# Graph layer: edge messages, grouped attention, MLP and layer norm

A Trainium2 kernel in Tile, and a series of changes to it. Each change is traced through the code, then its result is given.

The fast path walks 128 blocks of 1024 edges: it gathers source rows into `xs`, multiplies edge attributes by `we` into `pe` PSUM tiles, adds and applies Relu into `msg`, and sums by destination with one-hot matmuls into `pw` and then `l2`, which is added to the node chunk's `xT`. Between blocks, `Work` interleaves generators for 16 chunks of 512 nodes: `attention_front`, `attention_back` (softmax over groups of 32 nodes) and `dense`. In the block loop the tensor engine follows the code's order throughout; the vector and scalar engines do so until block `NV`. Tags with fixed buffer counts (`at` 3, `pe` 2, `pw` 1) share PSUM, and semaphores generated from tracked reads and writes order the engines. A general path runs under `tc.If(wide > 0)`.

## The inputs

The reference program's inputs, by name, type and shape:

~~~text
x: float32 [8192, 256]
src: int32 [131072]
dst: int32 [131072]
edge_attr_64: float32 [131072, 64]
L0_gnn_w_e: float32 [64, 256]
L0_gnn_b_e: float32 [256]
L0_gnn_w1: float32 [256, 256]
L0_gnn_b1: float32 [256]
L0_gnn_w2: float32 [256, 256]
L0_gnn_b2: float32 [256]
L0_gnn_bn1_g: float32 [256]
L0_gnn_bn1_b: float32 [256]
L0_gnn_in_w: float32 [768, 256]
L0_gnn_in_b: float32 [768]
L0_gnn_out_w: float32 [256, 256]
L0_gnn_out_b: float32 [256]
L0_gnn_bn2_g: float32 [256]
L0_gnn_bn2_b: float32 [256]
L0_gnn_m_w1: float32 [256, 512]
L0_gnn_m_b1: float32 [512]
L0_gnn_m_w2: float32 [512, 256]
L0_gnn_m_b2: float32 [256]
L0_gnn_bn3_g: float32 [256]
L0_gnn_bn3_b: float32 [256]
~~~

## The kernel

This version passes the check below. Parts that the changes do not touch are left out, as marked.

~~~python
from contextlib import ExitStack
import concourse.bass as bass
import concourse.tile as tile
from concourse import mybir
from concourse.bass import ds
from concourse.masks import make_identity
from concourse._compat import with_exitstack
FP = mybir.dt.float32
I32 = mybir.dt.int32
AF = mybir.ActivationFunctionType
ALU = mybir.AluOpType
AX = mybir.AxisListType
PSUM = bass.MemoryType.PSUM
DRAM = bass.MemoryType.DRAM
PE = mybir.EngineType.PE
P = 128
N, C, E, ED, H, NPG = 8192, 256, 131072, 64, 4, 32
DH = C // H
KC = C // P
BE = 1024
NB = E // BE
NH = 4
WN = P // NH
TJ = BE // NH // P
TB = NH * TJ
QR = 32
EQ = P // QR
NPB = N // NB
WB = 160
WL = 48
CH = 512
NCH = N // CH
BPC = NB // NCH
TN = CH // P
GT = P // NPG
NX = 20
ND = 2
NV = 26
TAIL = 104
SPLIT = 122
AGG_ROWS = N + 2 * P
AHEAD = 10.0
LATE = 12.0
TAIL_LATE = 10.6
TE = 1
RS = 1.0 / (1.0 + 1e-5) ** 0.5
LN_EPS = 1e-5
REST = -1.0
PAUSE = -2.0
def slack(b):
    p = min(max(0.5, b / NB), (b + 1) / NB) if b < NB // 2 else max(min(0.5, (b + 1) / NB), b / NB)
    return min(WL, -8 * (-(2 + 2 * WL * (p * (1 - p)) ** 0.5) // 8))
SLACK = [int(slack(b)) for b in range(NB)]
def first_node(b):
    return b * NPB - SLACK[b]
def window(b):
    return NPB + 2 * SLACK[b]
VECS = ["b1", "b2", "bn1_g", "bn1_b", "in_b", "out_b", "bn2_g", "bn2_b", "m_b1", "m_b2", "bn3_g", "bn3_b"]
@with_exitstack
def gnn_kernel(ctx: ExitStack, tc: tile.TileContext, x, src, dst, edge_attr, w, out):
    nc = tc.nc
    const = ctx.enter_context(tc.tile_pool(name="const", bufs=1))
    dram = ctx.enter_context(tc.tile_pool(name="dram", bufs=1, space=DRAM))
    srcd = const.tile([P, ND * NH, TJ], I32, name="srcd")
    for b in range(ND):
        for m in range(EQ):
            (nc.sync, nc.scalar)[m % 2].dma_start(
                srcd[m * QR : (m + 1) * QR, b * NH : (b + 1) * NH, :],
                src[b * BE : (b + 1) * BE].rearrange("(g j r m) -> m r g j", j=TJ, r=QR, m=EQ)[m],
            )
    ident = const.tile([P, P], FP, name="ident")
    make_identity(nc, ident)
    iota_n = const.tile([P, WB], FP, name="iota_n")
    nc.gpsimd.iota(iota_n, pattern=[[1, WB]], base=0, channel_multiplier=0, allow_small_or_imprecise_dtypes=True)
    iota_p = const.tile([P, 1], FP, name="iota_p")
    nc.gpsimd.iota(iota_p, pattern=[[0, 1]], base=0, channel_multiplier=1, allow_small_or_imprecise_dtypes=True)
    eps_t = const.tile([P, 1], FP, name="eps_t")
    nc.vector.memset(eps_t, LN_EPS)
    sel = const.tile([P, P], FP, name="sel")
    nc.vector.memset(sel, 0.0)
    for h in range(2):
        nc.vector.memset(sel[h * ED : h * ED + 1, :], 1.0)
    xb = dram.tile([N, C], FP, name="xb")
    agg = dram.tile([AGG_ROWS, C], FP, name="agg")
    srci = const.tile([P, NB, TB], I32, name="srci")
    rel = const.tile([P, NB, TB], FP, name="rel")
    wrow = const.tile([P, NB], FP, name="wrow")
    width = const.tile([1, 1], I32, name="width")
    we = const.tile([P, C], FP, name="we")
    be = const.tile([P, C], FP, name="be")
    w1 = const.tile([P, KC, C], FP, name="w1")
    w2 = const.tile([P, KC, C], FP, name="w2")
    mw1 = const.tile([P, KC, 2 * C], FP, name="mw1")
    mw2 = const.tile([P, 2 * KC, C], FP, name="mw2")
    inT = const.tile([P, KC, 3 * C], FP, name="inT")
    outT = const.tile([P, KC, C], FP, name="outT")
    nrows = sum(w[v].shape[0] // P for v in VECS)
    vec = const.tile([P, nrows], FP, name="vec")
    col = {}
    r = 0
    for v in VECS:
        n = w[v].shape[0] // P
        col[v] = (r, n)
        r += n
    def v_(name, i=0, n=1):
        return vec[:, col[name][0] + i : col[name][0] + i + n]
    bd = const.tile([P, TN, H, GT, NPG], FP, name="bd")
    s1 = const.tile([P, KC], FP, name="s1")
    s2 = const.tile([P, KC], FP, name="s2")
    s3 = const.tile([P, KC], FP, name="s3")
    s12 = const.tile([P, KC], FP, name="s12")
    cA = const.tile([P, KC], FP, name="cA")
    c3 = const.tile([P, KC], FP, name="c3")
    diag = const.tile([P, KC, P], FP, name="diag")
    c3row = const.tile([P, C], FP, name="c3row")
    fast = ExitStack()
    epool = fast.enter_context(tc.tile_pool(name="edge", bufs=1))
    npool = fast.enter_context(tc.tile_pool(name="node", bufs=1))
    pps = fast.enter_context(tc.tile_pool(name="fast_ps", bufs=1, space=PSUM))
    def bank():
        return pps.tile([P, CH], FP, name="at", tag="at", bufs=3)
    def bank2():
        return pps.tile([P, 2, CH], FP, name="pe", tag="pe", bufs=2)
    xs_of, fetches, marks, mark_at = {}, [], [], [0.0, 0]
    def matmul(ps, *args, **kw):
        ins = nc.tensor.matmul(ps, *args, **kw).ins
        if marks and marks[-1][1] is ps.tensor:
            marks.pop()
        marks.append([mark_at[0], ps.tensor, ins])
    def begin(t, spread=0.0):
        new = marks[mark_at[1] :]
        for i, mark in enumerate(new):
            mark[0] += spread * (i + 1) / len(new)
        mark_at[:] = [t, len(marks)]
    def hold_fetches():
        i = 0
        for n, fetch in enumerate(fetches):
            if n:
                tc.add_manual_dep(
# ... lines 140 to 144 left out
            if i:
                tc.add_manual_dep(
# ... lines 147 to 149 left out
    def gather(b):
        xs = epool.tile([P, NH, TJ, C], FP, name="xs", tag="xs", bufs=4)
# ... lines 152 to 164 left out
    def load_edges(b):
        ea = ea_of[b] = epool.tile([P, QR + NH * EQ * ED], FP, name="ea", tag="ea", bufs=2)
        for j in range(TJ):
            for i in range(ED // QR):
                p0, c0 = j * ED + i * QR, (1 - i) * QR
                nc.sync.dma_start(
                    ea[p0 : p0 + QR, c0 : c0 + NH * EQ * ED].rearrange("r (g d) -> r g d", g=NH),
                    edge_attr[b * BE : (b + 1) * BE, :].rearrange("(g j r m) d -> j r g (m d)", j=TJ, r=QR, m=EQ)[j],
                )
# ... lines 174 to 176 left out
    def between():
        for do in spots:
            do()
    def edge_transpose(b):
        ea = ea_of.pop(b)
        eaT = eaT_of[b] = epool.tile([P, NH * EQ, QR], FP, name="eaT", tag="eaT", bufs=2)
        nc.vector.transpose(eaT, ea[:, QR:].rearrange("p (g d) -> p g d", d=ED)[:, :, :QR])
    pe_of, msg_of, oh_of, pw_of, newest = {}, {}, {}, {}, {}
    def edge_products(b, pairs=range(0, NH, 2)):
        eaT = eaT_of[b].rearrange("p (h m) r -> p h (m r)", h=NH)
        for h in pairs:
            pe = bank2().rearrange("p i (u c) -> p i u c", u=2)
            half = [slice(i * ED, (i + 1) * ED) for i in range(2)]
            if b < NX:
                for i, rows in enumerate(half):
                    matmul(
                        pe[:, i], sel[rows, :], be[rows, None, :].to_broadcast([ED, 2, C]), start=True, stop=False, skip_group_check=True
                    )
            for u in range(2):
                for i, rows in enumerate(half):
                    matmul(
                        pe[:, i, u, :], eaT[rows, h + u], we[rows, :], start=(b >= NX), stop=True, skip_group_check=True
                    )
            pe_of[b, h] = pe
    def next_edges(b):
        if b < NB:
            edge_transpose(b)
        if b + 2 < NB:
            load_edges(b + 2)
    def edge_messages(b, pairs=range(0, NH, 2), of_pair=range(2)):
        xs = xs_of[b]
        if b not in msg_of:
            msg_of[b] = epool.tile([P, NH, TJ, C], FP, name="msg", tag="msg", bufs=3)
        msg = msg_of[b]
        n = 2 if b < NB - 1 else 1
        for h in pairs:
            pe = pe_of[b, h]
            for u in of_pair[::n]:
                hs = slice(h + u, h + u + n)
                for js in [slice(0, TJ)] if n == 2 or h + u < NH - 1 else [slice(j, j + 1) for j in range(TJ)]:
                    nc.vector.tensor_add(
                        msg[:, hs, js].rearrange("p u i c -> p i u c"), pe[:, js, u : u + n, :],
                        xs[:, hs, js].rearrange("p u i c -> p i u c"),
                    )
                    nc.scalar.activation(msg[:, hs, js], msg[:, hs, js], AF.Relu)
        between()
    def edge_hot(b):
        oh = oh_of[b] = epool.tile([P, TB, WN], FP, name="oh", tag="oh", bufs=2)
        for t0 in range(0, TB, TB // 2):
            ts = slice(t0, t0 + TB // 2)
            nc.vector.tensor_tensor(
                oh[:, ts],
                iota_n[:, None, :WN].to_broadcast([P, TB // 2, WN]),
                rel[:, b, ts, None].to_broadcast([P, TB // 2, WN]),
                ALU.is_equal,
            )
    def group_sums(pw, i, b, turns):
        for h, j in turns:
            matmul(
                pw[h * WN : (h + 1) * WN, i, :], oh_of[b][:, h * TJ + j, :], msg_of[b][:, h, j, :],
                start=(j == 0), stop=(j == TJ - 1), skip_group_check=True,
            )
    def some_sums(b, turns):
        if b not in pw_of:
            pw_of[b] = pps.tile([P, 2, C], FP, name="pw", tag="pw", bufs=1)
        group_sums(pw_of[b], 0, b, turns)
    def edge_sums(blocks):
        n = len(blocks)
        pw = pw_of.pop(blocks[0], None)
        if pw is None:
            pw = pps.tile([P, 2, C], FP, name="pw", tag="pw", bufs=1)
            for i, b in enumerate(blocks):
                group_sums(pw, i, b, [(h, j) for j in range(TJ) for h in range(NH)])
        ws = epool.tile([P, 2, C], FP, name="ws", tag="ws", bufs=2)
        newest["ws"] = nc.scalar.copy(ws[:, :n], pw[:, :n]).ins
        oh2 = epool.tile([P, 2, WB], FP, name="oh2", tag="oh2")
        for i, b in enumerate(blocks):
            wn = window(b)
            nc.vector.tensor_scalar(oh2[:, i, :wn], iota_n[:, :wn], wrow[:, b : b + 1], None, ALU.is_equal)
        return blocks, ws, oh2
    def edge_place(blocks, ws, oh2):
        l2 = pps.tile([P, KC, C], FP, name="l2", tag="pw", bufs=1)
        last = len(blocks) - 1
        n = first_node(blocks[0])
        for i, b in enumerate(blocks):
            at, wn = first_node(b) - n, window(b)
            for k in range(KC):
                matmul(
                    l2[:, k, at : at + wn], ws[:, i, k * P : (k + 1) * P], oh2[:, i, :wn],
                    start=(i == 0 and k == 0), stop=(i == last), skip_group_check=True,
                )
        end = max(first_node(b) + window(b) for b in blocks)
        for c in range(max(n, 0) // CH, (min(end, N) - 1) // CH + 1):
            assert chunk[c]["v"]
            a, z = max(n, c * CH), min(end, (c + 1) * CH)
            xT = chunk[c]["xT"][:, :, a - c * CH : z - c * CH]
            newest["xT"] = nc.vector.tensor_add(xT, l2[:, :, a - n : z - n], xT).ins
    chunk = [{} for _ in range(NCH)]
    stated = [True]
    def load_nodes(n0, st, pool):
        xn = st["xn"] = pool.tile([P, TN, C], FP, name="xn", tag="xn", bufs=4)
        nc.sync.dma_start(xn, x[ds(n0, CH), :].rearrange("(t p) c -> p t c", p=P))
    with tc.tile_pool(name="setup", bufs=1) as sp:
        srci_r = npool.tile([P, BE], I32, name="srci_r", tag="y")
        nc.sync.dma_start(srci_r, src.rearrange("(s e) -> s e", s=NB))
        load_edges(0)
        dsti_r = npool.tile([P, BE], I32, name="dsti_r", tag="h1")
# ... lines 284 to 288 left out
        in_r = npool.tile([P, 3 * KC, C], FP, name="in_r", tag="m1")
        out_r = npool.tile([P, KC, C], FP, name="out_r", tag="vn")
        vec_r = npool.tile([nrows, P], FP, name="vec_r", tag="pr")
# ... lines 292 to 298 left out
        srcf = npool.tile([P, NH * TJ, EQ, QR], FP, name="srcf", tag="zT")
        nc.vector.tensor_copy(srcf, srci_r.rearrange("s (t r m) -> s t m r", r=QR, m=EQ))
        for h in range(NH):
            ps = bank()[:, : TJ * NB].rearrange("p (j s) -> p j s", j=TJ)
            for j in range(TJ):
                nc.tensor.transpose(ps[:, j, :], srcf[:, h * TJ + j].rearrange("s m r -> s (m r)"), ident)
            nc.vector.tensor_copy(srci[:, :, h * TJ : (h + 1) * TJ].rearrange("p s j -> p j s"), ps)
        for b in range(2):
            edge_transpose(b)
            load_edges(b + 2)
        edge_products(0)
        next_edges(2)
        edge_messages(0)
        nc.vector.memset(bd, 0.0)
        def turned(rows, cols, no):
            for o in range(no):
                ps = bank()[:, : KC * P].rearrange("p (k n) -> p k n", k=KC)
                for k in range(KC):
                    nc.tensor.transpose(ps[:, k, :], rows[:, o, k * P : (k + 1) * P], ident)
                nc.scalar.copy(cols[:, :, o * P : (o + 1) * P], ps)
        turned(in_r, inT, 3 * KC)
        ps = bank()[:, :nrows]
        nc.tensor.transpose(ps, vec_r, ident[:nrows, :nrows])
        nc.vector.tensor_copy(vec, ps)
        for s, g in ((s1, "bn1_g"), (s2, "bn2_g"), (s3, "bn3_g")):
            nc.vector.tensor_scalar(s, v_(g, 0, KC), RS, None, ALU.mult)
        nc.vector.tensor_add(s12, s1, s2)
        t1 = sp.tile([P, KC], FP, name="t1")
        t2 = sp.tile([P, KC], FP, name="t2")
        nc.vector.tensor_mul(t1, s1, v_("b2", 0, KC))
        nc.vector.tensor_mul(t2, s2, v_("out_b", 0, KC))
        nc.vector.tensor_add(t1, t1, v_("bn1_b", 0, KC))
        nc.vector.tensor_add(t2, t2, v_("bn2_b", 0, KC))
        nc.vector.tensor_add(cA, t1, t2)
        t3 = sp.tile([P, KC], FP, name="t3")
        nc.vector.tensor_mul(t3, s3, v_("m_b2", 0, KC))
        nc.vector.tensor_add(c3, t3, v_("bn3_b", 0, KC))
        turned(out_r, outT, KC)
        dstf = npool.tile([P, NH * TJ, EQ, QR], FP, name="dstf", tag="oT")
        nc.vector.tensor_copy(dstf, dsti_r.rearrange("s (t r m) -> s t m r", r=QR, m=EQ))
        dst3 = dstf.rearrange("s (h j) m r -> s h (j m r)", j=TJ)
        lo = sp.tile([P, NH], FP, name="lo")
        hi = sp.tile([P, NH], FP, name="hi")
# ... lines 342 to 350 left out
        base = sp.tile([P, 1], FP, name="base")
        top = sp.tile([P, 1], FP, name="top")
        wide_by = sp.tile([P, 1], FP, name="wide_by")
# ... lines 354 to 364 left out
        over = sp.tile([P, 3, NH], FP, name="over")
# ... lines 366 to 370 left out
        worst = sp.tile([P, 1], FP, name="worst")
        nc.vector.tensor_reduce(worst, over.rearrange("p a h -> p (a h)"), AX.X, ALU.max)
        lo2 = npool.tile([P, NH, WN], FP, name="lo2", tag="qk")
        nc.vector.tensor_copy(lo2, lo[:, :, None].to_broadcast([P, NH, WN]))
        iota_w = sp.tile([P, 1], FP, name="iota_w")
        nc.vector.tensor_copy(iota_w, iota_p)
        for h in range(1, NH):
            step = sp.tile([P, 1], FP, name="step", tag="step", bufs=2)
            nc.vector.tensor_scalar(step, iota_p, float(h * WN), float(-WN), ALU.is_ge, ALU.mult)
            nc.vector.tensor_add(iota_w, iota_w, step)
        ps = bank()[:, : 2 * NB].rearrange("p (i s) -> p i s", i=2)
        nc.tensor.transpose(ps[:, 0, :], lo2.rearrange("p h n -> p (h n)"), ident)
        nc.tensor.transpose(ps[:, 1, :], worst.to_broadcast([P, P]), ident)
        nc.vector.tensor_scalar(wrow, ps[:, 0, :], iota_w, None, ALU.add)
        widthf = sp.tile([1, 1], FP, name="widthf")
        nc.vector.tensor_reduce(widthf, ps[0:1, 1, :], AX.X, ALU.max)
        nc.vector.tensor_scalar(widthf, widthf, 0.0, None, ALU.max)
        nc.vector.tensor_copy(width, widthf)
    def attention_front(n0, st, pool, bank):
        if "xn" not in st:
            load_nodes(n0, st, pool)
            yield REST
        xn = st["xn"]
        xT = st["xT"] = pool.tile([P, KC, CH], FP, name="xT", tag="xT", bufs=4)
        hA = st["hA"] = pool.tile([P, KC, CH], FP, name="hA", tag="hA", bufs=4)
        for k in range(KC):
            ps = bank()
            for t in range(TN):
                nc.tensor.transpose(ps[:, t * P : (t + 1) * P], xn[:, t, k * P : (k + 1) * P], ident)
            nc.scalar.copy(xT[:, k, :], ps)
            nc.scalar.activation(
                hA[:, k, :], xT[:, k, :], AF.Identity, scale=s12[:, k : k + 1], bias=cA[:, k : k + 1]
            )
        yield 0.9
        qk = st["qk"] = pool.tile([P, 2 * KC, CH], FP, name="qk", tag="qk")
        for o in range(2 * KC):
            ps = bank()
            for k in range(KC):
                matmul(
                    ps, inT[:, k, o * P : (o + 1) * P], xT[:, k, :], start=(k == 0), stop=(k == KC - 1)
                )
            nc.scalar.activation(qk[:, o, :], ps, AF.Identity, bias=v_("in_b", o))
            st["front"] = o == 2 * KC - 1
            yield 1.7
    def attention_back(st, pool, bank, bank2):
        xT, hA, qk = st["xT"], st["hA"], st["qk"]
        vn = pool.tile([P, TN, C], FP, name="vn", tag="vn")
        for t0 in range(0, TN, 2):
            ps = bank()
            for t in range(t0, t0 + 2):
                for k in range(KC):
# ... lines 422 to 428 left out
            nc.vector.tensor_copy(vn[:, t0 : t0 + 2, :].rearrange("p t c -> p (t c)"), ps)
            st["v"] = t0 + 2 == TN
            yield 1.7
        pr = pool.tile([P, TN, H, NPG], FP, name="pr", tag="pr")
        for hh in range(H // 2):
            two = bank2()
            for t in range(TN):
                for s in range(2):
                    a = t * P
                    matmul(
                        two[:, s, a : a + P],
                        qk[s * DH : (s + 1) * DH, hh, a : a + P],
                        qk[s * DH : (s + 1) * DH, KC + hh, a : a + P],
                        start=True,
                        stop=True,
                    )
            two4 = two.rearrange("p s (t k) -> p s t k", t=TN)
            for g in range(GT):
                q = slice(g * NPG, (g + 1) * NPG)
                nc.scalar.copy(pr[q, :, 2 * hh : 2 * hh + 2, :].rearrange("p t s k -> p s t k"), two4[q, :, :, q])
        st["scores"] = True
        yield 1.8
        prf = pr.rearrange("p t h k -> p (t h k)")
        pr3 = pr.rearrange("p t h k -> p (t h) k")
        mx = pool.tile([P, TN * H], FP, name="mx", tag="mx")
        nc.vector.tensor_reduce(mx, pr3, AX.X, ALU.max)
        parts = [slice(a, a + H) for a in range(0, TN * H, H)]
        for q in parts:
            nc.vector.tensor_sub(pr3[:, q], pr3[:, q], mx[:, q, None].to_broadcast([P, H, NPG]))
        nc.scalar.activation(prf, prf, AF.Exp, scale=1.0 / DH**0.5)
        yield PAUSE if stated[0] else 0.0
        sm = pool.tile([P, TN * H], FP, name="sm", tag="sm")
        nc.vector.tensor_reduce(sm, pr3, AX.X, ALU.add)
        nc.vector.reciprocal(sm, sm)
        for q in parts:
            nc.vector.tensor_mul(pr3[:, q], pr3[:, q], sm[:, q, None].to_broadcast([P, H, NPG]))
        for g in range(GT):
            q = slice(g * NPG, (g + 1) * NPG)
            nc.vector.transpose(bd[q, :, :, g, :].rearrange("p t h q -> p (t h) q"), pr3[q])
        yield REST
        oT = pool.tile([P, KC, CH], FP, name="oT", tag="oT")
        for k in range(KC):
            ps = bank()
            for t in range(TN):
                for s in range(2):
                    h = 2 * k + s
                    matmul(
                        ps[s * DH : (s + 1) * DH, t * P : (t + 1) * P],
                        vn[:, t, h * DH : (h + 1) * DH],
                        bd[:, t, h].rearrange("p g q -> p (g q)"),
                        start=True,
                        stop=True,
                    )
            nc.scalar.activation(oT[:, k, :], ps, AF.Identity, bias=v_("in_b", 2 * KC + k))
# ... lines 483 to 494 left out
    def dense(n0, st, pool, bank, a=0, z=CH, own=("h1", "m1", "zT", "y", "")):
# ... lines 496 to 502 left out
        def layer(wt, nk, o, act):
            ps = bank()[:, :w]
            for k in range(nk):
                matmul(
                    ps, wt[:, k, o * P : (o + 1) * P], act[:, k, :], start=(k == 0), stop=(k == nk - 1)
                )
            return ps
        h1 = pool.tile([P, KC, w], FP, name="h1", tag=own[0])
# ... lines 511 to 518 left out
        m1 = pool.tile([P, 2 * KC, w], FP, name="m1", tag=own[1])
# ... lines 520 to 522 left out
        zT = pool.tile([P, KC, w], FP, name="zT", tag=own[2])
# ... lines 524 to 527 left out
        y = pool.tile([P, nt, C], FP, name="y", tag=own[3])
        st6 = pool.tile([P, TN, 6], FP, name="st", tag="st" + own[4])
        mv = pool.tile([P, TN, 2], FP, name="mv", tag="mv" + own[4])
# ... lines 531 to 548 left out
        rstd = pool.tile([P, TN], FP, name="rstd", tag="rstd" + own[4])
# ... lines 550 to 565 left out
    def dense_rows(n0, st, pool, bank, a, own=("h1", "m1", "zT", "y", ""), ahead=False):
# ... lines 567 to 569 left out
        y = pool.tile([P, C], FP, name="y", tag=own[3])
        st6 = pool.tile([P, 6], FP, name="st", tag="st" + own[4])
        mv = pool.tile([P, 2], FP, name="mv", tag="mv" + own[4])
        rstd = pool.tile([P, 1], FP, name="rstd", tag="rstd" + own[4])
        xc = pool.tile([P, C], FP, name="xc", tag=own[2])
        nc.vector.tensor_add(xc, st["xn"][:, a // P, :], c3row)
        def sum_of_x():
            ps = bank()[:, :C]
            nc.tensor.matmul(ps, ident, xc, start=True, stop=False, skip_group_check=True)
            return ps
        def layer(wt, nk, outs, act):
            ps = [bank()[:, :P] for _ in outs]
            for k in range(nk):
                for i, o in enumerate(outs):
                    nc.tensor.matmul(
                        ps[i], wt[:, k, o * P : (o + 1) * P], act[:, k, :], start=(k == 0), stop=(k == nk - 1)
                    )
            return zip(outs, ps)
# ... lines 588 to 590 left out
        h1 = pool.tile([P, KC, P], FP, name="h1", tag=own[0])
# ... lines 592 to 600 left out
        m1 = pool.tile([P, 2 * KC, P], FP, name="m1", tag=own[1])
# ... lines 602 to 629 left out
    steps = [[("m1", 0, 2), ("y", 2, 1)], [("h1", 3, 1), ("zT", 4, 1)], [("m1", 5, 2), ("y", 7, 1)],
             [("h1", 8, 1), ("zT", 9, 1)], [("m1", 10, 2), ("y", 12, 1)], [("h1", 13, 1), ("zT", 14, 1)],
             [("y", 15, 1)]]
    def rows(ap, c, n):
        return ap[c * CH : (c + n) * CH, :].rearrange("(p t) c -> p t c", p=P)
    def copy_load(i):
        for tag, c, n in steps[i] if i < len(steps) else []:
            xp = xp_of[c] = npool.tile([P, n * TN, C], FP, name="xp", tag=tag)
            nc.sync.dma_start(xp, rows(x, c, n))
    def copy_stream(i):
        for _, c, n in steps[i] if 0 <= i < len(steps) else []:
            xp = xp_of[c]
            for r in range(n * TN):
                nc.vector.tensor_add(xp[:, r, :], xp[:, r, :], be)
                if r == n * TN - 1:
                    nc.sync.dma_start(rows(xb, c, n), xp)
                    xp_of.pop(c)
                yield
    copying = [iter(())]
    def copy_some(n=1):
        for _ in range(n):
            next(copying[0], None)
    class Work:
        def __init__(self, n):
            self.streams = [[] for _ in range(n)]
            self.rest, self.turn, self.owed = [0] * n, 0, 0.0
            self.at, self.placed_at = [0.0] * n, 0.0
        def add(self, stream, ready, gen):
            self.streams[stream].append((ready, gen))
        def may(self, i):
            s = self.streams[i]
            return s and not self.rest[i] and s[0][0]()
        def run(self, us):
            self.owed += us
            n = len(self.streams)
            self.rest = [max(r - 1, 0) for r in self.rest]
            while self.owed > 0:
                turns = [i % n for i in range(self.turn, self.turn + n)]
                i = next((i for i in turns if self.may(i)), None)
                if i is None:
                    break
                t = next(self.streams[i][0][1], None)
                if t is None:
                    self.streams[i].pop(0)
                elif t in (REST, PAUSE):
                    self.rest[i] = 2 if t == REST else 1
                else:
                    self.owed -= t
                    self.turn = (i + 1) % n
                    if t > 0:
                        between()
            self.owed = min(self.owed, 2.0)
        def step(self, t, until):
            n = len(self.streams)
            for i in [k % n for k in range(self.turn, self.turn + n)]:
                while self.streams[i] and self.streams[i][0][0]() and t >= self.at[i]:
                    d = next(self.streams[i][0][1], None)
                    if d is None:
                        self.streams[i].pop(0)
                        self.at[i] = max(self.at[i], self.placed_at)
                    elif d == REST:
                        self.at[i] = t + 6.0
                    elif d > 0:
                        t += d
                        self.at[i], self.turn = t + 0.5, (i + 1) % n
                        return t
            later = [a for a, q in zip(self.at, self.streams) if q and q[0][0]() and a > t]
            return min([until, *later])
        def finish(self):
            while any(self.streams):
                self.run(1e9)
    BACK, FRONT, DENSE, DENSE2 = range(4)
    work = Work(4)
    PER = 5.1
    PER_X = 4.2
    OTHER = ("vn", "qk", "oT", "pr", "o")
    placed = -1
    with tc.manual_schedule(engines={PE}):
        def last_of(c, z=CH):
            return max(b for b in range(NB) if first_node(b) < c * CH + z)
        def summed(c, z=CH):
            last = last_of(c, z)
            return lambda: placed >= last and chunk[c].get("done") and not xp_of and b > 2
        for c in range(NCH):
            st, before, same = chunk[c], chunk[c - 1], chunk[c - 4]
            front = attention_front(c * CH, st, npool, bank)
            if c < 2:
                next(front)
            work.add(
                FRONT,
                lambda c=c, b=before, s=same: (c < 1 or b.get("scores"))
                and (c < 4 or s.get("dense")),
                front,
            )
            work.add(BACK, lambda s=st: s.get("front"), attention_back(st, npool, bank, bank2))
            if c < NCH - 2:
                work.add(DENSE, summed(c), dense(c * CH, st, npool, bank))
        def banks_of_last():
            one = bank2()
            yield one[:, 0]
            yield bank()
            yield bank()
            two = bank2()
            yield bank()
            yield two[:, 0]
            yield two[:, 1]
            yield one[:, 1]
            yield bank()
            yield bank()
# ... lines 739 to 742 left out
        ):
            own = [OTHER] if i == DENSE2 else []
            if c < NCH - 1:
                d = dense(c * CH, chunk[c], npool, bank, a, z, *own)
            elif z < CH:
                d = dense_rows(c * CH, chunk[c], npool, bank, a, *own)
            else:
                d = last_part = dense_rows(c * CH, chunk[c], npool, lambda: next(last_banks), a, ahead=True)
            ready = summed(c, z)
            if i == DENSE2:
                ready = lambda r=ready: r() and chunk[NCH - 1].get("done")
            work.add(i, ready, d)
        spots.append(copy_some)
        early = ExitStack()
        early.enter_context(tc.manual_schedule(engines={mybir.EngineType.DVE, mybir.EngineType.Activation}))
        sums, waiting = None, []
        b = 0
        while b < TAIL:
            if b == NV:
                early.close()
                stated[0] = False
            blocks, per = range(b, b + 2), 2 * (PER_X if b < NX else PER)
            begin(10.035 * b + max(LATE, min(22.0 + (b > 8) * 4, 46.0 - b)), 20.07)
            copying[0] = copy_stream(b // 2 - 1)
            for i in blocks:
                if i + 2 < NB:
                    gather(i + 2)
                if 4 <= i < 8:
                    wt, name = ((w1, "w1"), (w2, "w2"), (mw1, "m_w1"), (mw2, "m_w2"))[i - 4]
                    nc.sync.dma_start(wt, w[name].rearrange("(k p) m -> p k m", p=P))
            if b == 12:
                ps = bank()[:, : 2 * C].rearrange("p (i c) -> p i c", i=2)
                for i, cols in enumerate((s3, c3)):
                    for k in range(KC):
                        nc.tensor.transpose(
                            ps[:, i, k * P : (k + 1) * P], cols[:, k : k + 1].to_broadcast([P, P]), ident
                        )
                nc.vector.tensor_mul(mw2, mw2, ps[:, 0, None, :].to_broadcast([P, 2 * KC, C]))
                nc.vector.tensor_copy(c3row, ps[:, 1, :])
                for k in range(KC):
                    nc.vector.tensor_scalar(diag[:, k], ident, s3[:, k : k + 1], None, ALU.mult)
            if b:
                edge_products(b)
                edge_messages(b)
                next_edges(b + 2)
            if waiting:
                sums = edge_sums(waiting)
            waiting = list(blocks)
            if not stated[0]:
                work.run(0.35 * per)
            edge_products(b + 1)
            edge_messages(b + 1)
            next_edges(b + 3)
            if stated[0]:
                for i in blocks:
                    edge_hot(i)
                    copy_some(2)
            work.run((0.3 if stated[0] else 0.1) * per)
            copy_load(b // 2)
            if sums:
                edge_place(*sums)
                placed, sums = sums[0][-1], None
            work.run(0.2 * per)
            if not stated[0]:
                for i in blocks:
                    edge_hot(i)
            work.run((0.5 if stated[0] else 0.35) * per)
            copy_some(4 * TN)
            b += 2
        came = [7.9 + 10.035 * (i + 1) for i in range(NB)]
        t, l, s = came[b - 2] + 20, b - 2, b - 2
        p, m = [b, 0], [b, 0]
        added = dict((i, came[i] + 2.0) for i in range(b))
        half, summed_at, bank_free = {}, {}, t
        last_sums = [(h, j) for h in range(NH) for j in range(TJ)]
        work.at = [t] * len(work.streams)
        begin(0.0, 20.07)
        def onward(at):
            last = 0 if at[0] < SPLIT else NH - 1 if at is m and at[0] == NB - 1 else 1
            at[:] = [at[0] + 1, 0] if at[1] == last else [at[0], at[1] + 1]
        while l < NB:
            begin(t - TAIL_LATE)
            times = [1e9] * 4
            if l < s:
                times[0] = summed_at[l] + (1.5 if l < SPLIT else 0.7)
            elif s < m[0]:
                times[1] = max(added[s] + 1.2, bank_free)
                if s == NB - 1:
                    times[1] = max(came[s] + (0.9 if s in pw_of else -0.6), bank_free)
            if p[0] < min(SPLIT, NB):
                if m[0] == p[0]:
                    times[2] = added[p[0] - 1]
            elif p[0] < NB and (p[0] - 1, p[1]) < tuple(m):
                times[2] = half.get((p[0] - 1, p[1]), added[p[0] - 1])
            if (m[0], m[1] // 2 if m[0] == NB - 1 else m[1]) < tuple(p):
                times[3] = came[m[0]]
                if m[0] == NB - 1:
                    times[3] -= 2.5 * (NH - 1 - m[1]) + 0.7
                elif m[0] >= SPLIT and not m[1]:
                    times[3] -= 2.5
            if t >= times[0]:
                edge_place(*sums)
                placed = l
                t += 0.75 if l < SPLIT else 0.6
                bank_free = work.placed_at = t + 0.7
                l += 1
            elif t >= times[1]:
                if s < NB - 1:
                    sums = edge_sums([s])
# ... lines 852 to 894 left out
    with tc.If(wide > 0):
        with tc.tile_pool(name="gen", bufs=1) as pool, tc.tile_pool(name="gen_ps", bufs=1, space=PSUM) as ps_pool:
            iota_g = pool.tile([P, P], FP, name="iota_g")
            nc.vector.tensor_copy(iota_g, iota_n[:, :P])
            before = pool.tile([P, P], FP, name="before")
            nc.vector.tensor_scalar(before, iota_g, iota_p, None, ALU.is_lt)
            spare = pool.tile([P, 1], FP, name="spare")
            nc.vector.tensor_scalar(spare, iota_p, float(AGG_ROWS - P), None, ALU.add)
            zeros = pool.tile([P, C], FP, name="zeros")
# ... lines 904 to 907 left out
            with tc.For_i(0, E, P * TE) as e0:
                ea = pool.tile([P, TE, ED], FP, name="gea")
                nc.sync.dma_start(ea, edge_attr[ds(e0, P * TE), :].rearrange("(p j) d -> p j d", j=TE))
                si = pool.tile([P, TE], I32, name="gsi")
                nc.sync.dma_start(si, src[ds(e0, P * TE)].rearrange("(p j) -> p j", j=TE))
                di = pool.tile([P, TE], I32, name="gdi")
                nc.sync.dma_start(di, dst[ds(e0, P * TE)].rearrange("(p j) -> p j", j=TE))
                df = pool.tile([P, TE], FP, name="gdf")
                nc.vector.tensor_copy(df, di)
                xs = pool.tile([P, TE, C], FP, name="gxs")
# ... lines 918 to 924 left out
                for j in range(TE):
                    tp = ps_pool.tile([ED, P], FP, name="gtp", bufs=1)
                    nc.tensor.transpose(tp, ea[:, j, :], ident)
                    et = pool.tile([ED, P], FP, name="get", bufs=2)
                    nc.scalar.copy(et, tp)
                    pe = ps_pool.tile([P, C], FP, name="gpe", bufs=2)
                    nc.tensor.matmul(pe, et, we[:ED, :], start=True, stop=True)
                    msg = pool.tile([P, C], FP, name="gmsg", bufs=2)
# ... lines 933 to 935 left out
                    pt = ps_pool.tile([P, P], FP, name="gpt", bufs=1)
                    nc.tensor.transpose(pt, d.to_broadcast([P, P]), ident)
                    same = pool.tile([P, P], FP, name="gsame", bufs=2)
                    nc.vector.tensor_scalar(same, pt, d, None, ALU.is_equal)
                    pw = ps_pool.tile([P, C], FP, name="gpw", bufs=2)
                    nc.tensor.matmul(pw, same, msg, start=True, stop=True)
                    ws = pool.tile([P, C], FP, name="gws", bufs=2)
                    nc.vector.tensor_copy(ws, pw)
                    dup = pool.tile([P, 4], FP, name="gdup", bufs=2)
                    scr = pool.tile([P, P], FP, name="gscr", bufs=2)
# ... lines 946 to 951 left out
                    wi = pool.tile([P, 1], I32, name="gwi", bufs=2)
# ... lines 953 to 960 left out
        with tc.tile_pool(name="gfin", bufs=1) as pool, tc.tile_pool(name="gfin_ps", bufs=1, space=PSUM) as ps_pool:
            def gbank():
                return ps_pool.tile([P, CH], FP, name="gat", tag="gat", bufs=4)
            def gbank2():
                return ps_pool.tile([P, 2, CH], FP, name="gat2", tag="gat2", bufs=2)
            with tc.For_i(0, N, CH) as n0:
# ... lines 967 to 971 left out
                tn = pool.tile([P, TN, C], FP, name="tn")
# ... lines 973 to 980 left out
_WEIGHTS = ["w_e", "b_e", "w1", "b1", "w2", "b2", "bn1_g", "bn1_b", "in_w", "in_b", "out_w", "out_b",
            "bn2_g", "bn2_b", "m_w1", "m_b1", "m_w2", "m_b2", "bn3_g", "bn3_b"]
_INS = ["x", "src", "dst", "edge_attr_64"] + [f"L0_gnn_{n}" for n in _WEIGHTS]
def kernel(**inputs):
# ... lines 985 to 989 left out
    for name in _INS:
        a = _np.ascontiguousarray(inputs[name])
        arrays[f"in_{name}_dram"] = a
        args[name] = nc.dram_tensor(
            f"in_{name}_dram", a.shape, mybir.dt.from_np(a.dtype), kind="ExternalInput"
        ).ap()
    out = nc.dram_tensor("out_0_dram", (N, C), FP, kind="ExternalOutput").ap()
# ... lines 997 to 1004 left out
~~~

## The check

Each version is built for the chip and then run in the instruction-level simulator with its race detector on. The run must end, and the outputs must be finite and agree with the reference within bounds. A version can fail by a data race (a PSUM bank conflict among them), a semaphore race, a deadlock, NaN or inf, wrong values, a read of memory that it has not written, or a refusal by the build. The simulator fills memory that was never written with NaN and refuses most reads of bytes that still belong to an earlier tile. Tile gives a tile its slot at its first write; tiles of one tag take their slots in the order in which the code first writes them, while other ready work may be reordered; a deadlock over slots is found when the kernel is built.

## Change 1, to the kernel above

~~~diff
--- before.py
+++ after.py
@@ -430,31 +430,27 @@
             st["v"] = t0 + 2 == TN
             yield 1.7
         pr = pool.tile([P, TN, H, NPG], FP, name="pr", tag="pr")
-        for hh in range(H // 2):
-            two = bank2()
-            for t in range(TN):
-                for s in range(2):
-                    a = t * P
-                    matmul(
-                        two[:, s, a : a + P],
-                        qk[s * DH : (s + 1) * DH, hh, a : a + P],
-                        qk[s * DH : (s + 1) * DH, KC + hh, a : a + P],
-                        start=True,
-                        stop=True,
-                    )
-            two4 = two.rearrange("p s (t k) -> p s t k", t=TN)
-            for g in range(GT):
-                q = slice(g * NPG, (g + 1) * NPG)
-                nc.scalar.copy(pr[q, :, 2 * hh : 2 * hh + 2, :].rearrange("p t s k -> p s t k"), two4[q, :, :, q])
+        sc = bank().rearrange("p (t h k) -> p t h k", t=TN, h=H)
+        for t in range(TN):
+            for hh in range(H // 2):
+                for g in range(GT):
+                    q, n = slice(g * NPG, (g + 1) * NPG), slice(t * P + g * NPG, t * P + (g + 1) * NPG)
+                    for s in range(2):
+                        rows = slice(s * DH, (s + 1) * DH)
+                        matmul(
+                            sc[q, t, 2 * hh + s, :], qk[rows, hh, n], qk[rows, KC + hh, n],
+                            start=True, stop=True, skip_group_check=True,
+                        )
         st["scores"] = True
         yield 1.8
         prf = pr.rearrange("p t h k -> p (t h k)")
         pr3 = pr.rearrange("p t h k -> p (t h) k")
+        sc3 = sc.rearrange("p t h k -> p (t h) k")
         mx = pool.tile([P, TN * H], FP, name="mx", tag="mx")
-        nc.vector.tensor_reduce(mx, pr3, AX.X, ALU.max)
+        nc.vector.tensor_reduce(mx, sc3, AX.X, ALU.max)
         parts = [slice(a, a + H) for a in range(0, TN * H, H)]
         for q in parts:
-            nc.vector.tensor_sub(pr3[:, q], pr3[:, q], mx[:, q, None].to_broadcast([P, H, NPG]))
+            nc.vector.tensor_sub(pr3[:, q], sc3[:, q], mx[:, q, None].to_broadcast([P, H, NPG]))
         nc.scalar.activation(prf, prf, AF.Exp, scale=1.0 / DH**0.5)
         yield PAUSE if stated[0] else 0.0
         sm = pool.tile([P, TN * H], FP, name="sm", tag="sm")
~~~

The change computes only the 32-by-32 diagonal score blocks, puts all heads in one `bank()` tile `sc`, and lets the vector engine read `sc` directly. Two things are to be checked: whether matmuls on rows 0–63 and rows 64–127 of `qk` never write one bank and quadrant of `sc` together, and whether holding `sc` across `yield 1.8` leaves enough `at` slots for the other streams.

For one `q` the inner `for s in range(2)` issues a matmul on `qk` rows 0–63 and then one on rows 64–127. Each contracts 64 rows into 32 output partitions, so the pair uses row tiles 0 and 64 of one tiling mode. `sc` is a single `bank()` tile of 512 fp32 per partition, 2 KiB, exactly one bank. At `t` = 0, `hh` = 0, `g` = 0 the first matmul writes columns 0–31 and the second columns 32–63, both on partitions 0–31.

The two calls stand back to back in the PE queue with no wait between them. The Trainium skill's PSUM page says that writes from different row tiles of one tiling mode into one bank and quadrant collide, raising error 1004 from four fp32 columns up, and leaves their synchronisation to software. Here 32 columns collide, unordered.

As for the slots, `sc` holds one of three, and a `FRONT` step empties its own `ps` before `yield 1.7`. The race comes at the first `s` pair, before `yield 1.8`.

Verdict: it fails with a data race.

Result: the version failed with a data race.

~~~text
PsumBankConflict: PSUM bank conflict (core 0): PE WRITE(at_676) and the earlier PE WRITE(at_676) both use PSUM bank 0, partitions 0-31, and nothing orders them: the earlier instruction is PE instruction #132 and engine PE is only synchronized with PE instructions through #99. PSUM collision: two Tensor Engine matmuls from different row tiles (stationary operands at SBUF partitions 0 and 64, tiling mode 64x32) write the same PSUM bank quadrant (partitions 0-31 and 0-31) without ordering. The PE array runs different row tiles of one tiling mode concurrently; on trn2 this is NRT error 1004 (PSUM_COLLISION) at 4 or more fp32 columns per matmul and silently wrong sums at 1-2 columns. Order the two with a semaphore wait, or put them on different banks. (neuron-cc's scheduler fences such pairs, in a pass concourse does not run; Tile serializes the accesses to each PSUM bank.)
[cut]
~~~

## Change 2, to the kernel above

~~~diff
--- before.py
+++ after.py
@@ -43,6 +43,7 @@
 LATE = 12.0
 TAIL_LATE = 10.6
 TE = 1
+LATE_ROWS = 40
 RS = 1.0 / (1.0 + 1e-5) ** 0.5
 LN_EPS = 1e-5
 REST = -1.0
@@ -76,7 +77,8 @@
     nc.gpsimd.iota(iota_p, pattern=[[0, 1]], base=0, channel_multiplier=1, allow_small_or_imprecise_dtypes=True)
     eps_t = const.tile([P, 1], FP, name="eps_t")
     nc.vector.memset(eps_t, LN_EPS)
-    sel = const.tile([P, P], FP, name="sel")
+    c3row = const.tile([P, C], FP, name="c3row")
+    sel = c3row[:, :P]
     nc.vector.memset(sel, 0.0)
     for h in range(2):
         nc.vector.memset(sel[h * ED : h * ED + 1, :], 1.0)
@@ -111,8 +113,8 @@
     s12 = const.tile([P, KC], FP, name="s12")
     cA = const.tile([P, KC], FP, name="cA")
     c3 = const.tile([P, KC], FP, name="c3")
-    diag = const.tile([P, KC, P], FP, name="diag")
-    c3row = const.tile([P, C], FP, name="c3row")
+    diag = be.rearrange("p (k n) -> p k n", k=KC)
+    kz = const.tile([P, KC, 2, CH], FP, name="kz")
     fast = ExitStack()
     epool = fast.enter_context(tc.tile_pool(name="edge", bufs=1))
     npool = fast.enter_context(tc.tile_pool(name="node", bufs=1))
@@ -310,6 +312,7 @@
         next_edges(2)
         edge_messages(0)
         nc.vector.memset(bd, 0.0)
+        nc.vector.memset(kz, 0.0)
         def turned(rows, cols, no):
             for o in range(no):
                 ps = bank()[:, : KC * P].rearrange("p (k n) -> p k n", k=KC)
@@ -402,14 +405,19 @@
                 hA[:, k, :], xT[:, k, :], AF.Identity, scale=s12[:, k : k + 1], bias=cA[:, k : k + 1]
             )
         yield 0.9
-        qk = st["qk"] = pool.tile([P, 2 * KC, CH], FP, name="qk", tag="qk")
+        qk = st["qk"] = pool.tile([P, KC, CH], FP, name="qk", tag="qk")
         for o in range(2 * KC):
             ps = bank()
             for k in range(KC):
                 matmul(
                     ps, inT[:, k, o * P : (o + 1) * P], xT[:, k, :], start=(k == 0), stop=(k == KC - 1)
                 )
-            nc.scalar.activation(qk[:, o, :], ps, AF.Identity, bias=v_("in_b", o))
+            if o < KC:
+                nc.scalar.activation(qk[:, o, :], ps, AF.Identity, bias=v_("in_b", o))
+            else:
+                for s in range(2):
+                    rows = slice(s * DH, (s + 1) * DH)
+                    nc.scalar.activation(kz[rows, o - KC, s, :], ps[rows], AF.Identity, bias=v_("in_b", o)[rows])
             st["front"] = o == 2 * KC - 1
             yield 1.7
     def attention_back(st, pool, bank, bank2):
@@ -432,17 +440,10 @@
         pr = pool.tile([P, TN, H, NPG], FP, name="pr", tag="pr")
         for hh in range(H // 2):
             two = bank2()
+            two4 = two.rearrange("p i (t s k) -> p (i t) s k", t=TN // 2, s=2)
             for t in range(TN):
-                for s in range(2):
-                    a = t * P
-                    matmul(
-                        two[:, s, a : a + P],
-                        qk[s * DH : (s + 1) * DH, hh, a : a + P],
-                        qk[s * DH : (s + 1) * DH, KC + hh, a : a + P],
-                        start=True,
-                        stop=True,
-                    )
-            two4 = two.rearrange("p s (t k) -> p s t k", t=TN)
+                a = t * P
+                matmul(two4[:, t], qk[:, hh, a : a + P], kz[:, hh, :, a : a + P], start=True, stop=True)
             for g in range(GT):
                 q = slice(g * NPG, (g + 1) * NPG)
                 nc.scalar.copy(pr[q, :, 2 * hh : 2 * hh + 2, :].rearrange("p t s k -> p s t k"), two4[q, :, :, q])
@@ -772,13 +773,19 @@
                     nc.sync.dma_start(wt, w[name].rearrange("(k p) m -> p k m", p=P))
             if b == 12:
                 ps = bank()[:, : 2 * C].rearrange("p (i c) -> p i c", i=2)
-                for i, cols in enumerate((s3, c3)):
+                for i, cols in enumerate((s3,)):
                     for k in range(KC):
                         nc.tensor.transpose(
                             ps[:, i, k * P : (k + 1) * P], cols[:, k : k + 1].to_broadcast([P, P]), ident
                         )
                 nc.vector.tensor_mul(mw2, mw2, ps[:, 0, None, :].to_broadcast([P, 2 * KC, C]))
-                nc.vector.tensor_copy(c3row, ps[:, 1, :])
+            if b == LATE_ROWS:
+                ps = bank()[:, :C]
+                for k in range(KC):
+                    nc.tensor.transpose(
+                        ps[:, k * P : (k + 1) * P], c3[:, k : k + 1].to_broadcast([P, P]), ident
+                    )
+                nc.vector.tensor_copy(c3row, ps)
                 for k in range(KC):
                     nc.vector.tensor_scalar(diag[:, k], ident, s3[:, k : k + 1], None, ALU.mult)
             if b:
~~~

The change places `sel` inside `c3row` and `diag` inside `be`, fills `c3row` and `diag` at block `LATE_ROWS`, and computes scores against a zero-padded key tile `kz`. Two things are to be checked: whether every read of `c3row` and `diag` by `dense` or `dense_rows` follows that fill, and whether every read of `sel` and `be`, any in the general path included, precedes it.

`dense_rows` reads `c3row` in `xc`; it is built only for chunk 15, whose `summed` needs `placed` at 122 or more, far past block 40. `sel` is read in `edge_products` under `if b < NX`, so up to block 19. `be` is read there and in `copy_stream`, whose last step, `i` = 6, runs at `b` = 14 and is drained by `copy_some(4 * TN)`. These reads lie on the right side of the fill.

What decides is the copy out of the scores. The new `two4` is `p (i t) s k`, so `two4[q, :, :, q]` runs over 4 `t`, 2 `s`, 32 `k`. The destination of `nc.scalar.copy` still has `.rearrange("p t s k -> p s t k")`: 2 `s`, 4 `t`, 32 `k`. Both hold 256 elements per partition and are paired in order, so destination run `4s + t` takes source run `2t' + s'`. Only (`s`, `t`) = (0, 0) and (1, 3) match; (0, 2) takes `t'` = 1 and (1, 2) takes `t'` = 3.

Softmax still normalises each row, so everything stays finite, but values are weighted by other tiles' and heads' scores.

Verdict: it gives wrong values.

Result: the version gave wrong values.

~~~text
output 0 (8192, 256): relative error 4.792e-02 (under 2e-2 is asked for); farthest at (1375, 173): 0.6482529640197754 for 1.6661921739578247
~~~

## Change 3, to the kernel above

~~~diff
--- before.py
+++ after.py
@@ -430,31 +430,29 @@
             st["v"] = t0 + 2 == TN
             yield 1.7
         pr = pool.tile([P, TN, H, NPG], FP, name="pr", tag="pr")
-        for hh in range(H // 2):
-            two = bank2()
-            for t in range(TN):
-                for s in range(2):
-                    a = t * P
-                    matmul(
-                        two[:, s, a : a + P],
-                        qk[s * DH : (s + 1) * DH, hh, a : a + P],
-                        qk[s * DH : (s + 1) * DH, KC + hh, a : a + P],
-                        start=True,
-                        stop=True,
-                    )
-            two4 = two.rearrange("p s (t k) -> p s t k", t=TN)
-            for g in range(GT):
-                q = slice(g * NPG, (g + 1) * NPG)
-                nc.scalar.copy(pr[q, :, 2 * hh : 2 * hh + 2, :].rearrange("p t s k -> p s t k"), two4[q, :, :, q])
+        HH = H // 2
+        scs = [x[:, : TN * HH * NPG].rearrange("p (t h k) -> p t h k", t=TN, h=HH) for two in (bank2(),) for x in (two[:, 0], two[:, 1])]
+        for t in range(TN):
+            for hh in range(HH):
+                for g in range(GT):
+                    q, n = slice(g * NPG, (g + 1) * NPG), slice(t * P + g * NPG, t * P + (g + 1) * NPG)
+                    for s in range(2):
+                        rows = slice(s * DH, (s + 1) * DH)
+                        matmul(
+                            scs[s][q, t, hh, :], qk[rows, hh, n], qk[rows, KC + hh, n],
+                            start=True, stop=True, skip_group_check=True,
+                        )
         st["scores"] = True
         yield 1.8
         prf = pr.rearrange("p t h k -> p (t h k)")
         pr3 = pr.rearrange("p t h k -> p (t h) k")
-        mx = pool.tile([P, TN * H], FP, name="mx", tag="mx")
-        nc.vector.tensor_reduce(mx, pr3, AX.X, ALU.max)
+        mx = pool.tile([P, 2, TN, HH], FP, name="mx", tag="mx")
+        prs = pr.rearrange("p t (h s) k -> p s t h k", s=2)
+        for s in range(2):
+            nc.vector.tensor_reduce(mx[:, s].rearrange("p t h -> p (t h)"), scs[s].rearrange("p t h k -> p (t h) k"), AX.X, ALU.max)
+        for s in range(2):
+            nc.vector.tensor_sub(prs[:, s], scs[s], mx[:, s, :, :, None].to_broadcast([P, TN, HH, NPG]))
         parts = [slice(a, a + H) for a in range(0, TN * H, H)]
-        for q in parts:
-            nc.vector.tensor_sub(pr3[:, q], pr3[:, q], mx[:, q, None].to_broadcast([P, H, NPG]))
         nc.scalar.activation(prf, prf, AF.Exp, scale=1.0 / DH**0.5)
         yield PAUSE if stated[0] else 0.0
         sm = pool.tile([P, TN * H], FP, name="sm", tag="sm")
~~~

The change computes only the diagonal score blocks, puts the two values of `s` in separate halves of a `bank2()` tile, and subtracts the maxima from there into `pr`. Two things are to be checked: whether `edge_products` can proceed on tag `pe` while `scs` is held across `yield 1.8`, and whether matmuls from the two row halves of `qk` always write different banks.

Tag `pe` has two slots, and `scs` keeps one from its first matmul until the two `tensor_sub` after `yield 1.8`. If `edge_products` comes in between, its pair `h` = 0 takes the other slot. For a slot, its pair `h` = 2 then waits only for the `tensor_add` of pair 0, which `edge_messages` issues on the vector engine ahead of the add for pair 2. That add needs `pe` of pair 0 and `xs`, nothing from `scs`. So even with the vector engine held to code order, pair 2 reuses pair 0's slot, and the subtractions follow.

The `bank2()` tile is `[P, 2, CH]` fp32: 2 KiB per half, two whole banks. `scs[0]` lies in `two[:, 0]` and `scs[1]` in `two[:, 1]`, each using 4 × 2 × 32 = 256 columns. Rows 0–63 (`s` = 0) write only the first bank, rows 64–127 only the second, so the row tiles never meet. The view `p t (h s) k` puts head `2 * hh + s` in its place, and the two subtractions fill all 512 elements of `pr` before Exp reads them.

Verdict: it passes the check.

Result: the version passed the check.

## Change 4, on top of change 3

~~~diff
--- before.py
+++ after.py
@@ -446,13 +446,11 @@
         yield 1.8
         prf = pr.rearrange("p t h k -> p (t h k)")
         pr3 = pr.rearrange("p t h k -> p (t h) k")
-        mx = pool.tile([P, 2, TN, HH], FP, name="mx", tag="mx")
-        prs = pr.rearrange("p t (h s) k -> p s t h k", s=2)
-        for s in range(2):
-            nc.vector.tensor_reduce(mx[:, s].rearrange("p t h -> p (t h)"), scs[s].rearrange("p t h k -> p (t h) k"), AX.X, ALU.max)
-        for s in range(2):
-            nc.vector.tensor_sub(prs[:, s], scs[s], mx[:, s, :, :, None].to_broadcast([P, TN, HH, NPG]))
+        mx = pool.tile([P, TN * H], FP, name="mx", tag="mx")
+        nc.vector.tensor_reduce(mx, pr3, AX.X, ALU.max)
         parts = [slice(a, a + H) for a in range(0, TN * H, H)]
+        for q in parts:
+            nc.vector.tensor_sub(pr3[:, q], pr3[:, q], mx[:, q, None].to_broadcast([P, H, NPG]))
         nc.scalar.activation(prf, prf, AF.Exp, scale=1.0 / DH**0.5)
         yield PAUSE if stated[0] else 0.0
         sm = pool.tile([P, TN * H], FP, name="sm", tag="sm")
~~~

The change replaces the reductions and subtractions that read `scs` with a `tensor_reduce` over `pr3` and in-place subtractions on `pr3`, leaving the score matmuls as they are. Two things are to be checked: whether every element of `pr` has been written with its score before `tensor_reduce` reads `pr3`, and whether the `bank2()` tile behind `scs` frees its `pe` slot when `edge_products` needs it.

The matmuls, 4 `t` × 2 `hh` × 4 `g` × 2 `s` = 64 of them, write `scs[s][q, t, hh, :]`, which lies in PSUM. In the version it starts from, the only instructions that carried those scores into `pr` were the two `tensor_sub` from `scs[s]` into `prs[:, s]`, and the diff deletes them. After `pr = pool.tile(...)` the first instruction to touch the tile is now `nc.vector.tensor_reduce(mx, pr3, AX.X, ALU.max)`, a read of all 512 elements per partition. The first write of `pr` is the in-place `tensor_sub` that follows it. Tag `pr` has one slot, and setup used it for `vec_r` (`tag="pr"`). In chunk 0 the reduction therefore reads bytes that `pr` has never written and that still belong to `vec_r`.

The `bank2()` tile has no reader left, so its `pe` slot is released once the 64 matmuls complete, and `edge_products` is not held up. The break is the reduction; on a chip it would turn leftover bytes into attention weights, since no score reaches `pr`.

Verdict: it reads memory that it has not written, or goes out of bounds.

Result: the version read memory that it had not written, or went out of bounds.

~~~text
RuntimeError: Attempt to read data for sbuf tensor pr_675 (id: 97) accessed memory that's potentially conflicting with
  - vec_r_189 (line 291, id: 42)
~~~
